# A change to a kernel

A Trainium2 kernel in raw Bass. Each change is traced through the code before it is run; then its result is given, and at the end why.

## The inputs

The reference program's inputs, by name, type and shape:

~~~text
x: float32 [6250, 256]
src: int32 [200000]
dst: int32 [200000]
edge_attr_16: float32 [200000, 16]
L0_gnn_W1: float32 [256, 256]
L0_gnn_att_src1: float32 [8, 32]
L0_gnn_att_dst1: float32 [8, 32]
L0_gnn_W_e1: float32 [16, 256]
L0_gnn_att_e1: float32 [8, 32]
L0_gnn_b1: float32 [256]
L0_gnn_W2: float32 [256, 256]
L0_gnn_att_src2: float32 [8, 32]
L0_gnn_att_dst2: float32 [8, 32]
L0_gnn_W_e2: float32 [16, 256]
L0_gnn_att_e2: float32 [8, 32]
L0_gnn_b2: float32 [256]
L1_gnn_W: float32 [256, 256]
L1_gnn_att_src: float32 [8, 32]
L1_gnn_att_dst: float32 [8, 32]
L1_gnn_bias: float32 [256]
L1_gnn_W_res: float32 [256, 256]
L1_gnn_ln1_g: float32 [256]
L1_gnn_ln1_b: float32 [256]
L1_gnn_ln2_g: float32 [256]
L1_gnn_ln2_b: float32 [256]
L1_gnn_ffn_w1: float32 [256, 1024]
L1_gnn_ffn_b1: float32 [1024]
L1_gnn_ffn_w2: float32 [1024, 256]
L1_gnn_ffn_b2: float32 [256]
~~~

## The kernel

This version passes the check below. Parts that the changes do not touch are left out, as marked.

~~~python
import numpy as np
import concourse.bass as bass
from concourse import mybir
from contextlib import ExitStack
F32 = mybir.dt.float32
I32 = mybir.dt.int32
BF16 = mybir.dt.bfloat16
ALU = mybir.AluOpType
ACT = mybir.ActivationFunctionType
AX = mybir.AxisListType
ENG = mybir.EngineType
N, E, F, H, C, ED = 6250, 200000, 256, 8, 32, 16
P = 128
HX = C + 1
ROW = H * HX
MSG = ROW + H
WINDOWS = -(-N // P)
TILES = WINDOWS + WINDOWS % 2
PAIRS = TILES // 2
CHUNKS = max(c for c in range(1, 6) if PAIRS % c == 0)
NP = TILES * P
G = 16
J = 2
S = G // J
STEP = J * P
STEP_BITS = STEP.bit_length() - 1
BLOCKS = -(-E // P)
STEPS = -(-(-(-E // STEP) + WINDOWS) // S) * S
T = STEPS * J
MACROS = T // G
NC = -(-T // P)
TP = NC * P
PAD_BLOCK = -(-E // STEP) * J
NB = PAD_BLOCK + J
REC = 2 * P + 4
SLOTS = 3
TAB = 5 * G + 1
# ... lines 38 to 41 left out
KT = F // P
# ... lines 43 to 46 left out
RANK_AFTER = {ready_macro(i): i for i in range(WINDOWS)}
assert len(RANK_AFTER) == WINDOWS
DUOS = -(-WINDOWS // 2)
def duo_ranks(k):
    return range(2 * k, min(2 * k + 2, WINDOWS))
# ... lines 52 to 57 stand in the diff
    def inc(self, ins):
        ins.then_inc(self.sem, 1)
        self.k += 1
        return self.k
    def wait(self, eng, k=None):
        eng.wait_ge(self.sem, self.k if k is None else k)
def build(nc, A, out):
    with ExitStack() as ctx:
        def sb(name, shape, dt=F32):
            return ctx.enter_context(nc.sbuf_tensor(name, shape, dt))
        def phase(run, *args):
            sems = []
            def sem(name):
                sems.append(nc.alloc_semaphore(name=name))
                return sems[-1]
            run(nc, sem, *args)
            nc.clear_and_free_semaphores(sems)
            nc.all_engine_barrier()
        d = {}
        d["htab"] = [nc.dram_tensor(f"htab{l}", [NP, ROW], F32).ap() for l in range(3)]
        d["x1"] = nc.dram_tensor("x1_dram", [NP, F], F32).ap()
        d["res"] = nc.dram_tensor("res_dram", [NP, F], F32).ap()
        d["nd"] = nc.dram_tensor("nd_dram", [TP, P], BF16).ap()
        d["link"] = nc.dram_tensor("link_dram", [TP, H, P + 1], F32).ap()
        d["ends"] = nc.dram_tensor("ends_dram", [3, TP + 2], F32).ap()
        d["tab"] = nc.dram_tensor("tab_dram", [MACROS, TAB], F32).ap()
        m = {}
        m["acc"] = sb("acc", [P, TILES, MSG])
        m["a_dst3"] = [sb("a_dst3_0", [P, TILES, 3, H], BF16)]
        m["e_self"] = sb("e_self", [P, TILES, H])
        m["ident"] = sb("ident", [P, P])
        m["iota"] = sb("iota", [P, P])
        m["pidx"] = sb("pidx", [P, 1])
        m["npidx"] = sb("npidx", [P, 1])
        m["src_t"] = sb("src_t", [P, TP], I32)
        m["nd_t"] = sb("nd_t", [P, TP])
        m["flag_t"] = sb("flag_t", [P, TP], BF16)
        m["of"] = sb("of", [33, STEPS], I32)
        m["n_of"] = sb("n_of", [1, TILES], I32)
        m["headsel"] = sb("headsel", [P, H])
        m["headsel_t"] = sb("headsel_t", [H, P])
        m["ones8"] = sb("ones8", [H, P])
        m["block"] = sb("block", [P, G])
        m["fb1"] = sb("fb1", [P, FT])
        m["cols"] = sb("cols", [P, 5, KT])
# ... lines 103 to 108 stand in the diff
            m["a_dst3"].append(sb_early("a_dst3_1", [P, TILES, 3, H], BF16))
            m["wx"] = [sb_early(f"wx{l}", [P, KT, ROW + H]) for l in range(3)]
            m["wres"] = sb_early("wres", [P, KT, F])
# ... lines 112 to 132 stand in the diff
        we_raw = sb("we_raw", [P, 2, F])
        we = sb("we", [P, 2, H])
        mask = sb("mask", [P, G // 2, H])
        ones = sb("ones", [P, P])
# ... lines 137 to 143 stand in the diff
        row_f = sb("row_f", [W, 2])
        rows = sb("rows", [W, 2, REC], I32)
        cut = sb("cut", [W, 2])
# ... lines 147 to 152 left out
        key = sb("key", [W, 1])
        diag = sb("diag", [W, 2, W])
        less = sb("less", [W, W])
        rank = sb("rank", [W, 1])
        first = sb("first", [W, 1])
        jfirst = sb("jfirst", [W, 1])
        jlast = sb("jlast", [W, 1])
# ... lines 160 to 172 stand in the diff
        link = sb("link", [P, NC, P + 1])
        srcf = sb("srcf", [P, NC, P])
        ends = sb("ends", [P, 3, NC])
        zeros = sb("zeros", [P, ROW])
        bias1 = sb("bias1", [1, 3, F])
        ends_t = sb("ends_t", [3 * NC, P])
        fr = sb("fr", [MACROS, 5, G])
# ... lines 180 to 198 stand in the diff
                sp.dma_start(m["wres"][:, :, :], A["L1_gnn_W_res"].rearrange("(k p) c -> p k c", p=P)
                             ).then_inc(w_in, 16)
                sp.dma_start(m["b2"][:, :], A["L0_gnn_b2"].partition_broadcast(P)).then_inc(w_in, 16)
                sp.dma_start(m["fb1"][:, :], A["ffn_b1_cols"]).then_inc(w_in, 16)
                for i, a in enumerate(("b1_cols", "g1_cols", "e1_cols", "g2_cols", "e2_cols")):
                    sp.dma_start(m["cols"][:, i, :], A[a]).then_inc(w_in, 16)
                for i, a in enumerate(("L1_gnn_bias", "L1_gnn_ln2_b", "L1_gnn_ffn_b2")):
                    sp.dma_start(bias1[:, i, :], A[a].rearrange("(a c) -> a c", a=1)).then_inc(w_in, 16)
                sp.wait_ge(const, 1)
                for t in (d["htab"][1], d["htab"][2]):
# ... lines 209 to 234 stand in the diff
                def own(ins, n=[0]):
                    n[0] += 1
                    ins.then_inc(pool_own, 1)
                    pool.wait_ge(pool_own, n[0])
                own(pool.iota(thr[:, :], pattern=[[P, 2]], base=0, channel_multiplier=P,
                              allow_small_or_imprecise_dtypes=True))
                pool.memset(ones[:, :], 1.0).then_inc(thr_ready, 1)
                own(pool.memset(m["ident"][:, :], 0.0))
                own(pool.affine_select(out=m["ident"][:, :], in_=m["ident"][:, :], compare_op=ALU.not_equal, fill=1.0,
                                       base=0, pattern=[[-1, P]], channel_multiplier=1))
# ... lines 245 to 270 left out
                own(pool.affine_select(out=m["block"][:, :], in_=m["block"][:, :], compare_op=ALU.is_ge, fill=0.0,
                                       base=0, pattern=[[-H, G]], channel_multiplier=1))
                own(pool.affine_select(out=m["block"][:, :], in_=m["block"][:, :], compare_op=ALU.is_ge, fill=0.0,
                                       base=H - 1, pattern=[[H, G]], channel_multiplier=-1))
                own(pool.memset(mask[:, :, :], 1.0))
                own(pool.affine_select(out=mask[:, :, :], in_=mask[:, :, :], compare_op=ALU.is_ge, fill=0.0,
                                       base=0, pattern=[[-ED, G // 2], [0, H]], channel_multiplier=1))
                own(pool.affine_select(out=mask[:, :, :], in_=mask[:, :, :], compare_op=ALU.is_ge, fill=0.0,
                                       base=ED - 1, pattern=[[ED, G // 2], [0, H]], channel_multiplier=-1))
                pool.sem_inc(const, 1)
                pool.wait_ge(idx_ready, 2)
                pool.nop(nofuse=True)
                for c in range(NC):
# ... lines 284 to 291 stand in the diff
                V = nc.vector
# ... lines 293 to 309 stand in the diff
                ch.inc(V.tensor_scalar(edge_i[:, 1:2], edge[:, 1:2], 1.0, None, ALU.subtract))
                then(V.tensor_tensor(full[:, :], edge[:, 1:2], edge[:, 0:1], ALU.is_gt))
                then(V.tensor_scalar(blk_i[:, :], edge_i[:, :], STEP_BITS, None, ALU.arith_shift_right))
                then(V.tensor_copy(blk[:, :], blk_i[:, :]))
                then(V.scalar_tensor_tensor(steps[:, :], blk[:, 1:2], 1.0, blk[:, 0:1], ALU.add, ALU.subtract))
                then(V.tensor_tensor(steps[:, :], steps[:, :], full[:, :], ALU.mult))
                dve.wait_ge(const, 1)
                then(V.scalar_tensor_tensor(key[:, :], steps[:, :], 64.0, m["pidx"][0:W, :], ALU.mult, ALU.add))
                ch.inc(V.tensor_scalar(diag[:, 0, :], m["ident"][0:W, 0:W], key[:, 0:1], None, ALU.mult))
# ... lines 319 to 359 stand in the diff
                ch.inc(V.tensor_copy(srcf[:, :, :], recs[:, :, 0:P]))
                then(V.tensor_tensor(ne[:, :, :], recs[:, :, P:2 * P], recs[:, :, P + 1:2 * P + 1], ALU.not_equal))
                then(V.reduce_sum(ends[:, 2, :], ne[:, :, 0:P - 1], axis=AX.X))
                dve.sem_inc(tr_ready, 1)
# ... lines 364 to 382 stand in the diff
                tabs = tab[:, 1:TAB].rearrange("p (a t) -> p a t", a=5)
                ch.inc(V.memset(tab[:, 0:1], 0.0))
                ch.inc(V.tensor_scalar(tabs[:, 2:4, :], xx[:, :, :], 1.0, BIG, ALU.subtract, ALU.mult))
                ch.inc(V.tensor_copy(tabs[:, 4, :], xx[:, 0, :]))
                then(V.tensor_scalar(f[:, 4, :], f[:, 4, :], 0.0, None, ALU.is_equal))
                then(V.tensor_tensor(xx[:, :, :], xx[:, :, :], f[:, 4, :].unsqueeze(1).to_broadcast([MACROS, 2, G]),
# ... lines 389 to 552 stand in the diff
                    ch.wait(dve)
# ... lines 554 to 559 stand in the diff
    W = MSG if l == 2 else ROW
    dl_in = sem("dl_in" + n_)
    ea_in = [sem(f"ea_in{b}" + n_) for b in range(2)]
    link_in = [sem(f"link_in{b}" + n_) for b in range(2)]
    tab_in = [sem(f"tab_in{b}" + n_) for b in range(2)]
    gathered = [sem(f"gathered{k}" + n_) for k in range(SLOTS)]
    (onehot_t_ready, onehot_ready, pre_ready, alpha_ready, turned, ends_ready, ends_t, carry_ready, carried, max_ready,
     max_back, zeros_ready, diff_ready, shift_ready, exp_ready, den_ready, rr_ready, weighted, summed, added, own, act_own) = (
        sem(k + n_) for k in ("onehot_t_ready", "onehot_ready", "pre_ready", "alpha_ready", "turned", "ends_ready",
# ... lines 569 to 571 left out
     proj_used, x1_ready, x1_out, res_mm, res_ready, res_out) = (
        sem(k + n_) for k in ("x_in", "x_used", "y_ready", "var_ready", "sd_ready", "scale_ready", "h_ready", "h_tr",
                              "h_t_ready", "proj", "row_ready", "row_out", "proj_used", "x1_ready", "x1_out",
                              "res_mm", "res_ready", "res_out"))
    (own_in, own_used, res_in, res_used, x1_in, dm_ready, f_ready, on_ready, o_tr, o_t_ready, o_t_used, up, gelu,
     down, sum_ready, var2_ready, sd2_ready, scale2_ready, out_ready, stored, w_in, fb_mm, fold_ready) = (
# ... lines 578 to 593 left out
    with ExitStack() as ctx:
        def sb(name, shape, dt=F32):
            return ctx.enter_context(nc.sbuf_tensor(name + n_, shape, dt))
# ... lines 597 to 601 left out
        link = sb("link", [P, 2, P + 1])
        tab = sb("tab", [H, 2, TAB])
# ... lines 604 to 620 left out
            h_t = sb("h_t", [P, KT, P])
            row = sb("row", [P, ROW])
# ... lines 623 to 628 left out
            h_in = sb("h_in", [P, F])
# ... lines 630 to 641 left out
            diag = sb("diag", [P, KT, P])
# ... lines 643 to 652 left out
            on = sb("on", [P, F])
# ... lines 654 to 677 left out
        with nc.Block() as block:
            @block.sync
            def _(sp):
                def load_macro(M):
# ... lines 682 to 687 left out
                    if has_ea:
                        _, at = nc.values_load_multi_w_load_instructions(
# ... lines 690 to 692 left out
                        for s in range(S):
                            t = s * J
                            q = t % (G // 2) * ED
                            sp.dma_start(ea[q:q + J * ED, b, t // (G // 2), :],
                                         A["ea_b"][bass.ds(at[s], J), :, :].rearrange("j d e -> (j d) e")
# ... lines 698 to 703 stand in the diff
                        sp.wait_ge(carry_ready, M - 1)
                    sp.dma_start(tab[:, b, :], d["tab"][M, :].partition_broadcast(H)).then_inc(tab_in[b], 16)
                def load_x(i):
                    if i >= 1:
                        sp.wait_ge(x_used, i)
                    sp.dma_start(x_buf[:, :], node_rows(A["x"], node_window(ENG.SP, i))).then_inc(x_in, 16)
                def store_nodes(i):
# ... lines 711 to 714 left out
                    sp.wait_ge(row_ready, i + 1)
                    sp.dma_start(node_rows(d["htab"][l + 1], n), row[:, :]).then_inc(row_out, 16)
# ... lines 717 to 763 left out
            def _(pool):
                for M in range(MACROS):
                    if M >= SLOTS:
                        pool.wait_ge(summed, (M - SLOTS + 1) * S)
                        pool.nop(nofuse=True)
                    for t in range(G):
                        at = M * G + t
                        pool.indirect_dma_start(
                            out=gbuf[:, M % SLOTS, t, 0:ROW], out_offset=None, in_=d["htab"][l],
                            in_offset=bass.IndirectOffsetOnAxis(ap=m["src_t"][:, at:at + 1], axis=0),
                        ).then_inc(gathered[M % SLOTS], 16)
# ... lines 775 to 1150 left out
            def _(dve):
# ... lines 1152 to 1154 left out
                def then(ins):
                    ch.inc(ins)
                    ch.wait(dve)
# ... lines 1158 to 1212 left out
                    V.tensor_scalar(drops[:, :], m["ident"][0:H, 0:H], drop[:, 0:1], tab[:, b, 4 * G + 1:4 * G + 2],
                                    ALU.mult, ALU.mult).then_inc(carry_ready, 1)
# ... lines 1215 to 1285 left out
                        V.tensor_scalar(diag[:, k, :], m["ident"][:, :], m["cols"][:, 3, k:k + 1], None, ALU.mult)
                        last = V.tensor_scalar(w1[:, k, :], w1[:, k, :], m["cols"][:, 3, k:k + 1], None, ALU.mult)
# ... lines 1288 to 1348 left out
                def body(M, ns, w):
# ... lines 1350 to 1407 left out
                            last_sums(i)
                    to(8)
# ... lines 1410 to 1415 stand in the diff
                then(V.memset(run_max[:, :, :], -BIG))
                then(V.tensor_scalar(tails[:, 0, 0:1], block16[:, 0:1], -BIG, None, ALU.mult))
# ... lines 1418 to 1451 left out
    A = {k: nc.dram_tensor(f"in_{k}", v.shape, mybir.dt.from_np(v.dtype), kind="ExternalInput").ap()
         for k, v in arrays.items()}
# ... lines 1454 to 1457 left out
~~~

## The check

Each version is built for the chip and then run in the instruction-level simulator with its race detector on. The run must end, and the outputs must be finite and agree with the reference within bounds. A version can fail by a data race, a semaphore race, a deadlock, NaN or inf, wrong values, a read of memory that it has not written, or a refusal by the build. The simulator fills memory that was never written with NaN and refuses most reads of bytes that still belong to an earlier tile.

## Change 1, to the kernel above

~~~diff
--- before.py
+++ after.py
@@ -52,6 +52,7 @@
 UP_AT = {ready_macro(duo_ranks(k)[-1]) + 3: k for k in range(DUOS)}
 DOWN_AT = {M + 1: k for M, k in UP_AT.items()}
 SUM_AT = {M + 2: k for M, k in UP_AT.items()}
+ORDERS_AT, COLUMNS_AT, SEL_AT, TURN_AT = 2, 4, 8, 16
 class Chain:
     def __init__(self, sem):
         self.sem, self.k = sem, 0
@@ -103,6 +104,7 @@
         m["brow2"] = sb("brow2", [1, F])
         m["ones1"] = sb("ones1", [1, P])
         psum = ctx.enter_context(nc.psum_tensor("psum", [P, 8, 512], F32))
+        m["link_out"] = [nc.alloc_semaphore(name=f"link_out{i}") for i in range(2)]
         with ExitStack() as early:
             def sb_early(name, shape, dt=F32):
                 return early.enter_context(nc.sbuf_tensor(name, shape, dt))
@@ -112,21 +114,35 @@
             m["webd"] = sb_early("webd", [P, 2, G // 2, H])
             m["b2"] = sb_early("b2", [P, F])
             m["brow"] = sb_early("brow", [1, ROW + H + F])
-            phase(setup, A, m, d, psum)
-            phase(nodes_in, A, m, d, psum)
+            phase(start, A, m, d, psum)
             for l in range(2):
                 phase(edges, A, m, d, psum, l)
         phase(edges, A, m, d, psum, 2, out)
-def setup(nc, sem, A, m, d, psum):
-    (w_in, first_in, const, thr_ready, row_in, to_pe, ps_done, idx_ready, recs_in, rows_ready, rows_out, link_out, ends_back,
-     tab_ready, tab_out, tr_ready, tr_done, tr_used, w_ready, sel_ready, dv, pool_own) = (
-        sem(k + "_s") for k in ("w_in", "first_in", "const", "thr_ready", "row_in", "to_pe", "ps_done", "idx_ready",
-                                "recs_in", "rows_ready", "rows_out", "link_out", "ends_back", "tab_ready", "tab_out", "tr_ready",
-                                "tr_done", "tr_used", "w_ready", "sel_ready", "dve", "pool"))
+def load_pair(dram, i):
+    return dram[i * 2 * P:(i + 1) * 2 * P, :].rearrange("(b p) c -> p b c", p=P)
+def start(nc, sem, A, m, d, psum):
+    chunk_in = [sem(f"x_in{c}") for c in range(CHUNKS)]
+    row_out = [sem(f"row_out{b}_s") for b in range(2)]
+    (w0_in, w_in, first_in, const, thr_ready, row_in, to_pe, ps_done, idx_ready, recs_in, ends_ready, ends_out, nd_ready,
+     nd_out, link_ready, ends_back, tab_ready, tab_out, tr_ready, tr_done, tr_used, w0_ready, w_ready, sel_ready, dv,
+     pool_own) = (
+        sem(k + "_s") for k in ("w0_in", "w_in", "first_in", "const", "thr_ready", "row_in", "to_pe", "ps_done",
+                                "idx_ready", "recs_in", "ends_ready", "ends_out", "nd_ready", "nd_out", "link_ready",
+                                "ends_back", "tab_ready", "tab_out", "tr_ready", "tr_done", "tr_used", "w0_ready",
+                                "w_ready", "sel_ready", "dve", "pool"))
+    (act_ready, h_tr, h_t_ready, proj, row_ready, adst_ready) = (
+        sem(k + "_s") for k in ("act_ready", "h_tr", "h_t_ready", "proj", "row_ready", "adst_ready"))
     W = WINDOWS
+    per = PAIRS // CHUNKS
+    link_out = m["link_out"]
     with ExitStack() as ctx:
         def sb(name, shape, dt=F32):
             return ctx.enter_context(nc.sbuf_tensor(name + "_s", shape, dt))
+        x_all = m["acc"][:, :, :].rearrange("p t c -> p (t c)")[:, 0:TILES * F].rearrange("p (t c) -> p t c", c=F)
+        h_in = sb("h_in", [P, 2, F])
+        h_t = sb("h_t", [P, 2, KT, P])
+        row = sb("row", [P, 2, 2, ROW])
+        a_dst = sb("a_dst", [P, TILES, H])
         w_raw = sb("w_raw", [P, 3, KT, F])
         att = sb("att", [P, 8, F])
         prod = sb("prod", [P, KT, F])
@@ -137,7 +153,6 @@
         iota_t = sb("iota_t", [W, TP])
         col_t = sb("col_t", [P, NC])
         firsts = sb("firsts", [W, BLOCKS], I32)
-        junk = sb("junk", [W, BLOCKS])
         thr = sb("thr", [W, 2])
         cnt = sb("cnt", [W, 2])
         row_i = sb("row_i", [W, 2], I32)
@@ -160,13 +175,11 @@
         cb = sb("cb", [W, 1])
         cw = sb("cw", [W, 1])
         is_rank = sb("is_rank", [W, TILES])
-        ge = sb("ge", [W, TP])
         inn = sb("inn", [W, TP])
         inb = sb("inb", [W, TP])
         idx = sb("idx", [P, NC], I32)
         base = sb("base", [P, NC])
         recs = sb("recs", [P, NC, REC], I32)
-        tmp = sb("tmp", [W, 1])
         nd = sb("nd", [P, NC, P])
         nd16 = sb("nd16", [P, NC, P], BF16)
         ne = sb("ne", [P, NC, P])
@@ -180,19 +193,34 @@
         tab = sb("tab", [MACROS, TAB])
         xx = sb("xx", [MACROS, 2, G])
         pads = sb("pads", [1, 1])
-        WL = 3 + 8 + 2 * (G // 2) + 1 + 1 + 1 + 5 + 3 + 4
+        WL = 2 + 6 + 2 * (G // 2) + 1 + 1 + 1 + 5 + 3 + 4
         GROUPS = -(-NC // 4)
+        psI = psum[:, 4, :]
+        cuts = [(0, min(512, STEPS)), (min(512, STEPS), STEPS)]
         with nc.Block() as block:
             @block.sync
             def _(sp):
-                sp.dma_start(firsts[:, :], A["first_dst"][0:BLOCKS].partition_broadcast(W)).then_inc(first_in, 16)
-                for l, w in enumerate(("L0_gnn_W1", "L0_gnn_W2", "L1_gnn_W")):
-                    sp.dma_start(w_raw[:, l, :, :], A[w].rearrange("(k p) c -> p k c", p=P)).then_inc(w_in, 16)
                 atts = ("L0_gnn_att_src1", "L0_gnn_att_dst1", "L0_gnn_att_src2", "L0_gnn_att_dst2",
                         "L1_gnn_att_src", "L1_gnn_att_dst", "L0_gnn_att_e1", "L0_gnn_att_e2")
-                for i, a in enumerate(atts):
-                    sp.dma_start(att[:, i, :], A[a].rearrange("h c -> (h c)").partition_broadcast(P)
-                                 ).then_inc(w_in, 16)
+                def load_att(i):
+                    return sp.dma_start(att[:, i, :], A[atts[i]].rearrange("h c -> (h c)").partition_broadcast(P))
+                def load_w(l, w):
+                    return sp.dma_start(w_raw[:, l, :, :], A[w].rearrange("(k p) c -> p k c", p=P))
+                def load_x(c):
+                    n = TILES // CHUNKS
+                    sp.dma_start(x_all[:, c * n:(c + 1) * n, :],
+                                 A["x"][c * n * P:(c + 1) * n * P, :].rearrange("(t p) c -> p t c", p=P)
+                                 ).then_inc(chunk_in[c], 16)
+                sp.dma_start(firsts[:, :], A["first_dst"][0:BLOCKS].partition_broadcast(W)).then_inc(first_in, 16)
+                load_w(0, "L0_gnn_W1").then_inc(w0_in, 16)
+                for i in range(2):
+                    load_att(i).then_inc(w0_in, 16)
+                for c in range(CHUNKS):
+                    load_x(c)
+                for l, w in ((1, "L0_gnn_W2"), (2, "L1_gnn_W")):
+                    load_w(l, w).then_inc(w_in, 16)
+                for i in range(2, 8):
+                    load_att(i).then_inc(w_in, 16)
                 for l, w in enumerate(("L0_gnn_W_e1", "L0_gnn_W_e2")):
                     for s in range(G // 2):
                         sp.dma_start(we_raw[ED * s:ED * s + ED, l, :], A[w]).then_inc(w_in, 16)
@@ -209,26 +237,28 @@
                     sp.dma_start(t[WINDOWS * P:NP, :], zeros[:, :]).then_inc(w_in, 16)
                 for t in (d["x1"], d["res"]):
                     sp.dma_start(t[WINDOWS * P:NP, :], zeros[:, 0:F]).then_inc(w_in, 16)
-                sp.wait_ge(rows_ready, 1)
+                sp.wait_ge(ends_ready, 1)
                 for a in range(3):
                     sp.dma_start(d["ends"][a, 1:TP + 1].rearrange("(c p) -> c p", p=P),
-                                 ends_t[a * NC:(a + 1) * NC, :]).then_inc(rows_out, 16)
-                sp.dma_start(d["ends"][1:2, 0:1], pads[:, :]).then_inc(rows_out, 16)
-                sp.dma_start(d["ends"][0:1, TP + 1:TP + 2], pads[:, :]).then_inc(rows_out, 16)
-                sp.wait_ge(rows_ready, 2)
-                sp.dma_start(d["nd"].rearrange("(c p) e -> p c e", p=P), nd16[:, :, :]).then_inc(rows_out, 16)
-                sp.wait_ge(rows_ready, 3)
+                                 ends_t[a * NC:(a + 1) * NC, :]).then_inc(ends_out, 16)
+                sp.dma_start(d["ends"][1:2, 0:1], pads[:, :]).then_inc(ends_out, 16)
+                sp.dma_start(d["ends"][0:1, TP + 1:TP + 2], pads[:, :]).then_inc(ends_out, 16)
+                sp.wait_ge(nd_ready, 1)
+                sp.dma_start(d["nd"].rearrange("(c p) e -> p c e", p=P), nd16[:, :, :]).then_inc(nd_out, 16)
+                sp.wait_ge(ends_out, 16 * 5)
+                for i, (r, at) in enumerate(((0, 1), (0, 2), (1, 0), (1, 1), (2, 1))):
+                    sp.dma_start(fr[:, i, :], d["ends"][r, at:at + T].rearrange("(m t) -> m t", t=G)
+                                 ).then_inc(ends_back, 16)
+                sp.wait_ge(link_ready, 1)
                 for c in range(NC):
+                    if c == 4:
+                        sp.wait_ge(tab_ready, 1)
+                        sp.dma_start(d["tab"], tab[:, :]).then_inc(tab_out, 16)
                     sp.dma_start(d["link"][c * P:(c + 1) * P, :, :],
-                                 link[:, c, :].unsqueeze(1).to_broadcast([P, H, P + 1])).then_inc(link_out, 16)
-                sp.wait_ge(rows_out, 16 * 6)
-                for i, (row, at) in enumerate(((0, 1), (0, 2), (1, 0), (1, 1), (2, 1))):
-                    sp.dma_start(fr[:, i, :], d["ends"][row, at:at + T].rearrange("(m t) -> m t", t=G)
-                                 ).then_inc(ends_back, 16)
-                sp.wait_ge(tab_ready, 1)
-                sp.dma_start(d["tab"], tab[:, :]).then_inc(tab_out, 16)
+                                 link[:, c, :].unsqueeze(1).to_broadcast([P, H, P + 1])
+                                 ).then_inc(link_out[min(c, 1)], 16)
                 sp.wait_ge(tab_out, 16)
-                sp.wait_ge(link_out, 16 * NC)
+                sp.wait_ge(nd_out, 16)
                 sp.wait_ge(w_in, 16 * WL)
             @block.gpsimd
             def _(pool):
@@ -284,8 +314,6 @@
                     pool.indirect_dma_start(
                         out=recs[:, c, :], out_offset=None, in_=A["recs"],
                         in_offset=bass.IndirectOffsetOnAxis(ap=idx[:, c:c + 1], axis=0)).then_inc(recs_in, 16)
-                pool.memset(m["acc"][:, :, :], 0.0).then_inc(const, 1)
-                pool.wait_ge(const, 3)
             @block.vector
             def _(dve):
                 ch = Chain(dv)
@@ -293,17 +321,30 @@
                 def then(ins):
                     ch.inc(ins)
                     ch.wait(dve)
+                def weights(l):
+                    for k in range(KT):
+                        raw = w_raw[:, l, k, :]
+                        heads = m["wx"][l][:, k, 0:ROW].rearrange("p (h x) -> p h x", x=HX)
+                        ch.inc(V.tensor_copy(heads[:, :, 0:C], raw.rearrange("p (h c) -> p h c", c=C)))
+                        for q in range(2):
+                            then(V.tensor_tensor(prod[:, q, :], raw, att[:, 2 * l + q, :], ALU.mult))
+                            to = (heads[:, :, C:HX].rearrange("p h o -> p (h o)") if q == 0
+                                  else m["wx"][l][:, k, ROW:ROW + H])
+                            then(V.reduce_sum(to, prod[:, q, :].rearrange("p (h c) -> p h c", c=C), axis=AX.X))
                 dve.wait_ge(thr_ready, 1)
                 then(V.tensor_scalar(thr[:, 0:1], ones[0:W, 0:1], thr[:, 0:1], None, ALU.mult))
                 dve.wait_ge(first_in, 16)
                 for q in range(2):
-                    then(V.tensor_scalar(junk[:, :], firsts[:, :], thr[:, q:q + 1], 0.0, ALU.is_lt, ALU.add,
+                    then(V.tensor_scalar(inn[:, 0:BLOCKS], firsts[:, :], thr[:, q:q + 1], 0.0, ALU.is_lt, ALU.add,
                                          accum_out=cnt[:, q:q + 1]))
                 then(V.tensor_scalar(row_f[:, :], cnt[:, :], 1.0, 0.0, ALU.subtract, ALU.max))
                 V.tensor_copy(row_i[:, :], row_f[:, :]).then_inc(idx_ready, 1)
+                dve.wait_ge(w0_in, 16 * 3)
+                weights(0)
+                dve.sem_inc(w0_ready, 1)
                 dve.wait_ge(row_in, 32)
                 for q in range(2):
-                    then(V.tensor_scalar(junk[:, 0:P], rows[:, q, P:2 * P], thr[:, q:q + 1], 0.0, ALU.is_lt, ALU.add,
+                    then(V.tensor_scalar(inn[:, 0:P], rows[:, q, P:2 * P], thr[:, q:q + 1], 0.0, ALU.is_lt, ALU.add,
                                          accum_out=cut[:, q:q + 1]))
                 then(V.scalar_tensor_tensor(edge[:, :], row_f[:, :], float(P), cut[:, :], ALU.mult, ALU.add))
                 ch.inc(V.tensor_copy(edge_i[:, 0:1], edge[:, 0:1]))
@@ -319,41 +360,47 @@
                 then(V.tensor_scalar(diag[:, 1, :], m["ident"][0:W, 0:W], steps[:, 0:1], None, ALU.mult))
                 dve.sem_inc(to_pe, 1)
                 dve.wait_ge(ps_done, 1)
-                then(V.tensor_scalar(less[:, :], psum[0:W, 0, 0:W], key[:, 0:1], 0.0, ALU.is_lt, ALU.add,
+                then(V.tensor_scalar(less[:, :], psI[0:W, 0:W], key[:, 0:1], 0.0, ALU.is_lt, ALU.add,
                                      accum_out=rank[:, 0:1]))
                 ch.inc(V.tensor_scalar(is_rank[:, :], m["iota"][0:W, 0:TILES], rank[:, 0:1], None, ALU.is_equal))
-                then(V.tensor_tensor(less[:, :], less[:, :], psum[0:W, 0, W:2 * W], ALU.mult))
+                then(V.tensor_tensor(less[:, :], less[:, :], psI[0:W, W:2 * W], ALU.mult))
                 then(V.reduce_sum(first[:, :], less[:, :], axis=AX.X))
                 ch.inc(V.tensor_scalar(jfirst[:, :], first[:, :], float(J), None, ALU.mult))
                 ch.inc(V.tensor_scalar(jlast[:, :], first[:, :], steps[:, 0:1], float(J), ALU.add, ALU.mult))
                 ch.inc(V.tensor_scalar(cb[:, :], blk[:, 0:1], first[:, 0:1], float(J), ALU.subtract, ALU.mult))
                 then(V.tensor_scalar(cw[:, :], m["pidx"][0:W, :], float(WINDOWS), None, ALU.subtract))
                 ch.inc(V.tensor_scalar(cb[:, :], cb[:, :], float(PAD_BLOCK), None, ALU.subtract))
-                then(V.tensor_scalar(ge[:, :], iota_t[:, :], jfirst[:, 0:1], None, ALU.is_ge))
-                then(V.scalar_tensor_tensor(inn[:, :], iota_t[:, :], jlast[:, 0:1], ge[:, :], ALU.is_lt, ALU.mult))
+                then(V.tensor_scalar(inb[:, :], iota_t[:, :], jfirst[:, 0:1], None, ALU.is_ge))
+                then(V.scalar_tensor_tensor(inn[:, :], iota_t[:, :], jlast[:, 0:1], inb[:, :], ALU.is_lt, ALU.mult))
                 then(V.scalar_tensor_tensor(inb[:, :], iota_t[:, :], cb[:, 0:1], inn[:, :], ALU.add, ALU.mult))
                 dve.sem_inc(to_pe, 1)
+                dve.wait_ge(w_in, 16 * WL)
+                weights(1)
                 dve.wait_ge(ps_done, 2)
-                then(V.tensor_scalar(idx[:, :], psum[:, 0, NC:2 * NC], float(PAD_BLOCK), None, ALU.add))
+                then(V.tensor_scalar(idx[:, :], psI[:, NC:2 * NC], float(PAD_BLOCK), None, ALU.add))
                 dve.sem_inc(idx_ready, 1)
-                ch.inc(V.tensor_scalar(base[:, :], psum[:, 0, 0:NC], float(WINDOWS), float(P), ALU.add, ALU.mult))
-                ch.inc(V.tensor_copy(m["n_of"][:, :], psum[0:1, 0, 64:64 + TILES]))
+                ch.inc(V.tensor_scalar(base[:, :], psI[:, 0:NC], float(WINDOWS), float(P), ALU.add, ALU.mult))
+                ch.inc(V.tensor_copy(m["n_of"][:, :], psI[0:1, 64:64 + TILES]))
                 dve.wait_ge(ps_done, 3)
-                for c in range(4):
-                    a, b = 512 * c, min(512 * c + 512, T)
-                    ch.inc(V.tensor_scalar(m["of"][0:1, a // J:b // J], psum[0:1, 1 + c, 0:b - a:J], float(WINDOWS), None,
+                for c, (a, b) in enumerate(cuts):
+                    ch.inc(V.tensor_scalar(m["of"][0:1, a:b], psum[0:1, 5 + c, 0:b - a], float(WINDOWS), None, ALU.add))
+                    ch.inc(V.tensor_scalar(m["of"][32:33, a:b], psum[32:33, 5 + c, 0:b - a], float(PAD_BLOCK), None,
                                            ALU.add))
-                dve.wait_ge(ps_done, 4)
-                for c in range(4):
-                    a, b = 512 * c, min(512 * c + 512, T)
-                    q = 1 + c if c == 3 else 5 + c
-                    ch.inc(V.tensor_scalar(m["of"][32:33, a // J:b // J], psum[32:33, q, 0:b - a:J], float(PAD_BLOCK),
-                                           None, ALU.add))
                 ch.wait(dve)
                 dve.sem_inc(tr_used, 1)
+                weights(2)
+                dve.wait_ge(const, 2)
+                for l in range(2):
+                    then(V.tensor_tensor(prod[:, l, :], we_raw[:, l, :], att[:, 6 + l, :], ALU.mult))
+                    then(V.reduce_sum(we[:, l, :], prod[:, l, :].rearrange("p (h c) -> p h c", c=C), axis=AX.X))
+                    then(V.tensor_tensor(m["webd"][:, l, :, :], mask[:, :, :],
+                                         we[:, l, :].unsqueeze(1).to_broadcast([P, G // 2, H]), ALU.mult))
+                dve.sem_inc(w_ready, 1)
                 ch.inc(V.memset(pads[:, :], -1.0))
                 ch.inc(V.memset(link[:, :, 0:1], 0.0))
                 ch.inc(V.memset(link[:, :, P:P + 1], 0.0))
+                ch.inc(V.tensor_tensor(m["brow2"][:, :], bias1[:, 1, :], bias1[:, 2, :], ALU.add))
+                then(V.memset(m["ones1"][:, :], 1.0))
                 dve.wait_ge(recs_in, 16 * NC)
                 ch.inc(V.tensor_copy(ends[:, 0, :], recs[:, :, P]))
                 ch.inc(V.tensor_copy(ends[:, 1, :], recs[:, :, 2 * P - 1]))
@@ -364,19 +411,19 @@
                 then(V.tensor_tensor(nd[:, :, :], base[:, :].unsqueeze(2).to_broadcast([P, NC, P]),
                                      recs[:, :, P:2 * P], ALU.subtract))
                 dve.sem_inc(tr_ready, 1)
-                dve.wait_ge(ps_done, 6)
-                V.tensor_copy(ends_t[:, :], psum[0:3 * NC, 1, 0:P]).then_inc(rows_ready, 1)
                 then(V.tensor_copy(nd16[:, :, :], nd[:, :, :]))
-                dve.sem_inc(rows_ready, 1)
+                dve.sem_inc(nd_ready, 1)
                 then(V.tensor_scalar(link[:, :, 1:P], ne[:, :, 0:P - 1], -BIG, None, ALU.mult))
-                dve.sem_inc(rows_ready, 1)
+                dve.sem_inc(link_ready, 1)
+                dve.wait_ge(ps_done, 5)
+                V.tensor_copy(ends_t[:, :], psI[0:3 * NC, 0:P]).then_inc(ends_ready, 1)
                 for g in range(GROUPS):
                     n = min(4, NC - 4 * g) * P
                     cols = slice(512 * g, 512 * g + n)
                     dve.wait_ge(tr_done, g + 1)
-                    V.tensor_copy(m["src_t"][:, cols], psum[:, 2 + 3 * (g % 2), 0:n])
-                    V.tensor_copy(m["nd_t"][:, cols], psum[:, 3 + 3 * (g % 2), 0:n])
-                    V.tensor_copy(m["flag_t"][:, cols], psum[:, 4 + 3 * (g % 2), 0:n]).then_inc(tr_used, 1)
+                    V.tensor_copy(m["src_t"][:, cols], psum[:, 5, 0:n])
+                    V.tensor_copy(m["nd_t"][:, cols], psum[:, 6, 0:n])
+                    V.tensor_copy(m["flag_t"][:, cols], psum[:, 7, 0:n]).then_inc(tr_used, 1)
                 dve.wait_ge(ends_back, 16 * 5)
                 f = fr
                 then(V.tensor_tensor(xx[:, :, :], f[:, 0:2, :], f[:, 2:4, :], ALU.is_equal))
@@ -389,164 +436,15 @@
                                      ALU.mult))
                 then(V.tensor_scalar(tabs[:, 0:2, :], xx[:, :, :], 1.0, BIG, ALU.subtract, ALU.mult))
                 dve.sem_inc(tab_ready, 1)
-                dve.wait_ge(w_in, 16 * WL)
-                for l in range(3):
-                    for k in range(KT):
-                        raw = w_raw[:, l, k, :]
-                        heads = m["wx"][l][:, k, 0:ROW].rearrange("p (h x) -> p h x", x=HX)
-                        ch.inc(V.tensor_copy(heads[:, :, 0:C], raw.rearrange("p (h c) -> p h c", c=C)))
-                        for q in range(2):
-                            then(V.tensor_tensor(prod[:, q, :], raw, att[:, 2 * l + q, :], ALU.mult))
-                            to = (heads[:, :, C:HX].rearrange("p h o -> p (h o)") if q == 0
-                                  else m["wx"][l][:, k, ROW:ROW + H])
-                            then(V.reduce_sum(to, prod[:, q, :].rearrange("p (h c) -> p h c", c=C), axis=AX.X))
-                dve.wait_ge(const, 2)
-                for l in range(2):
-                    then(V.tensor_tensor(prod[:, l, :], we_raw[:, l, :], att[:, 6 + l, :], ALU.mult))
-                    then(V.reduce_sum(we[:, l, :], prod[:, l, :].rearrange("p (h c) -> p h c", c=C), axis=AX.X))
-                    then(V.tensor_tensor(m["webd"][:, l, :, :], mask[:, :, :],
-                                         we[:, l, :].unsqueeze(1).to_broadcast([P, G // 2, H]), ALU.mult))
-                dve.sem_inc(w_ready, 1)
-                dve.wait_ge(ps_done, 7)
-                ch.inc(V.tensor_copy(m["brow"][:, 0:ROW + H], psum[0:1, 0, 0:ROW + H]))
-                ch.inc(V.tensor_tensor(m["brow"][:, ROW + H:], psum[0:1, 1, 0:F], bias1[:, 0, :], ALU.add))
-                ch.inc(V.tensor_tensor(m["brow2"][:, :], bias1[:, 1, :], bias1[:, 2, :], ALU.add))
+                dve.wait_ge(ps_done, 6)
+                ch.inc(V.tensor_copy(m["brow"][:, 0:ROW + H], psum[0:1, 5, 0:ROW + H]))
+                ch.inc(V.tensor_tensor(m["brow"][:, ROW + H:], psum[0:1, 6, 0:F], bias1[:, 0, :], ALU.add))
                 for k in range(KT):
                     ch.inc(V.tensor_scalar(m["wx"][2][:, k, :], m["wx"][2][:, k, :], m["cols"][:, 1, k:k + 1], None,
                                            ALU.mult))
                     ch.inc(V.tensor_scalar(m["wres"][:, k, :], m["wres"][:, k, :], m["cols"][:, 1, k:k + 1], None,
                                            ALU.mult))
-                then(V.memset(m["ones1"][:, :], 1.0))
-            @block.scalar
-            def _(act):
-                act.wait_ge(ps_done, 5)
-                nc.scalar.activation(m["headsel"][:, :], psum[:, 0, 128:128 + H], ACT.Copy).then_inc(sel_ready, 1)
-            @block.tensor
-            def _(pe):
-                M = nc.tensor
-                pe.wait_ge(to_pe, 1)
-                M.matmul(psum[0:W, 0, 0:2 * W], ones[0:W, 0:W], diag[:, :, :].rearrange("p a b -> p (a b)")
-                         ).then_inc(ps_done, 1)
-                pe.wait_ge(to_pe, 2)
-                for c in range(NC):
-                    M.matmul(psum[:, 0, c:c + 1], inn[:, c * P:(c + 1) * P], cw[:, :])
-                for c in range(NC):
-                    M.matmul(psum[:, 0, NC + c:NC + c + 1], inb[:, c * P:(c + 1) * P], ones[0:W, 0:1])
-                M.matmul(psum[0:1, 0, 64:64 + TILES], m["pidx"][0:W, :], is_rank[:, :]).then_inc(ps_done, 1)
-                for c in range(4):
-                    a, b = 512 * c, min(512 * c + 512, T)
-                    last = M.matmul(psum[0:1, 1 + c, 0:b - a], cw[:, :], inn[:, a:b])
-                last.then_inc(ps_done, 1)
-                for c in range(4):
-                    a, b = 512 * c, min(512 * c + 512, T)
-                    q = 1 + c if c == 3 else 5 + c
-                    if c == 3:
-                        pe.wait_ge(idx_ready, 2)
-                    last = M.matmul(psum[32:33, q, 0:b - a], ones[0:W, 0:1], inb[:, a:b])
-                last.then_inc(ps_done, 1)
-                pe.wait_ge(const, 2)
-                pe.wait_ge(tr_used, 1)
-                M.transpose(psum[:, 0, 128:128 + H], m["headsel_t"][:, :], m["ident"][0:H, 0:H]).then_inc(ps_done, 1)
-                pe.wait_ge(tr_ready, 1)
-                M.transpose(psum[0:3 * NC, 1, 0:P], ends[:, :, :].rearrange("p a c -> p (a c)"), m["ident"][:, :]
-                            ).then_inc(ps_done, 1)
-                pe.wait_ge(tr_ready, 2)
-                for g in range(GROUPS):
-                    if g >= 2:
-                        pe.wait_ge(tr_used, g)
-                    for a, tile in enumerate((srcf, nd, ne)):
-                        for c in range(4 * g, min(4 * g + 4, NC)):
-                            at = (c - 4 * g) * P
-                            last = M.transpose(psum[:, 2 + a + 3 * (g % 2), at:at + P], tile[:, c, :],
-                                               m["ident"][:, :])
-                    last.then_inc(tr_done, 1)
-                pe.wait_ge(w_ready, 1)
-                pe.wait_ge(sel_ready, 1)
-                for k in range(KT):
-                    M.matmul(psum[0:1, 0, 0:ROW + H], m["cols"][:, 2, k:k + 1], m["wx"][2][:, k, :],
-                             start=k == 0, stop=k == KT - 1)
-                for k in range(KT):
-                    last = M.matmul(psum[0:1, 1, 0:F], m["cols"][:, 2, k:k + 1], m["wres"][:, k, :],
-                                    start=k == 0, stop=k == KT - 1)
-                last.then_inc(ps_done, 1)
-def load_pair(dram, i):
-    return dram[i * 2 * P:(i + 1) * 2 * P, :].rearrange("(b p) c -> p b c", p=P)
-def nodes_in(nc, sem, A, m, d, psum):
-    chunk_in = [sem(f"x_in{c}") for c in range(CHUNKS)]
-    row_out = [sem(f"row_out{b}_n") for b in range(2)]
-    (act_ready, h_tr, h_t_ready, proj, row_ready, proj_used, own) = (
-        sem(k + "_n") for k in ("act_ready", "h_tr", "h_t_ready", "proj", "row_ready", "proj_used", "dve"))
-    per = PAIRS // CHUNKS
-    with ExitStack() as ctx:
-        def sb(name, shape, dt=F32):
-            return ctx.enter_context(nc.sbuf_tensor(name + "_n", shape, dt))
-        x_all = sb("x_all", [P, TILES, F])
-        h_in = sb("h_in", [P, 2, F])
-        h_t = sb("h_t", [P, 2, KT, P])
-        row = sb("row", [P, 2, 2, ROW])
-        a_dst = sb("a_dst", [P, TILES, H])
-        with nc.Block() as block:
-            @block.sync
-            def _(sp):
-                n = TILES // CHUNKS
-                for c in range(CHUNKS):
-                    sp.dma_start(x_all[:, c * n:(c + 1) * n, :],
-                                 A["x"][c * n * P:(c + 1) * n * P, :].rearrange("(t p) c -> p t c", p=P)
-                                 ).then_inc(chunk_in[c], 16)
-                for i in range(PAIRS):
-                    sp.wait_ge(row_ready, i + 1)
-                    sp.dma_start(load_pair(d["htab"][0], i), row[:, i % 2, :, :]).then_inc(row_out[i % 2], 16)
-                for b in range(2):
-                    sp.wait_ge(row_out[b], 16 * ((PAIRS + 1 - b) // 2))
-            @block.scalar
-            def _(act):
-                def activations(i):
-                    act.wait_ge(chunk_in[i // per], 16)
-                    if i >= 1:
-                        act.wait_ge(h_tr, 2 * i)
-                    nc.scalar.activation(h_in[:, :, :], x_all[:, 2 * i:2 * i + 2, :], ACT.Relu).then_inc(act_ready, 1)
-                activations(0)
-                for i in range(PAIRS):
-                    for b in range(2):
-                        act.wait_ge(h_tr, i * 2 + b + 1)
-                        if i >= 1:
-                            act.wait_ge(proj, i * 2 + b - 1)
-                        nc.scalar.activation(h_t[:, b, :, :], psum[:, b, 0:F].rearrange("p (k n) -> p k n", k=KT),
-                                             ACT.Copy).then_inc(h_t_ready, 1)
-                    if i + 1 < PAIRS:
-                        activations(i + 1)
-                    act.wait_ge(proj, i * 2 + 2)
-                    if i >= 2:
-                        act.wait_ge(row_out[i % 2], i // 2 * 16)
-                    nc.scalar.activation(row[:, i % 2, :, :], psum[:, 2:4, 0:ROW], ACT.Copy).then_inc(row_ready, 1)
-            @block.tensor
-            def _(pe):
-                for i in range(PAIRS):
-                    pe.wait_ge(act_ready, i + 1)
-                    for b in range(2):
-                        if i >= 1:
-                            pe.wait_ge(h_t_ready, i * 2 + b - 1)
-                        for k in range(KT):
-                            last = nc.tensor.transpose(psum[:, b, k * P:(k + 1) * P], h_in[:, b, k * P:(k + 1) * P],
-                                                       m["ident"][:, :])
-                        last.then_inc(h_tr, 1)
-                    for b in range(2):
-                        pe.wait_ge(h_t_ready, i * 2 + b + 1)
-                        if b == 0 and i >= 1:
-                            pe.wait_ge(row_ready, i)
-                            pe.wait_ge(proj_used, i)
-                        for k in range(KT):
-                            last = nc.tensor.matmul(psum[:, 2 + b, 0:ROW + H], h_t[:, b, k, :], m["wx"][0][:, k, :],
-                                                    start=k == 0, stop=k == KT - 1)
-                        last.then_inc(proj, 1)
-            @block.vector
-            def _(dve):
-                ch = Chain(own)
-                V = nc.vector
-                for i in range(PAIRS):
-                    dve.wait_ge(row_ready, i + 1)
-                    V.tensor_copy(a_dst[:, 2 * i:2 * i + 2, :], psum[:, 2:4, ROW:ROW + H]).then_inc(proj_used, 1)
-                dve.wait_ge(proj_used, PAIRS)
+                dve.wait_ge(adst_ready, PAIRS)
                 a, a3 = a_dst[:, :, :], m["a_dst3"][0]
                 for q in range(3):
                     ch.inc(V.tensor_copy(a3[:, :, q, :], a))
@@ -554,6 +452,116 @@
                     if q < 2:
                         ch.inc(V.tensor_tensor(a, a, a3[:, :, q, :], ALU.subtract))
                         ch.wait(dve)
+            @block.scalar
+            def _(act):
+                X = nc.scalar
+                def activations(i):
+                    act.wait_ge(chunk_in[i // per], 16)
+                    if i >= 1:
+                        act.wait_ge(h_tr, 2 * i)
+                    X.activation(h_in[:, :, :], x_all[:, 2 * i:2 * i + 2, :], ACT.Relu).then_inc(act_ready, 1)
+                activations(0)
+                for i in range(PAIRS):
+                    for b in range(2):
+                        act.wait_ge(h_tr, i * 2 + b + 1)
+                        if i >= 1:
+                            act.wait_ge(proj, i * 2 + b - 1)
+                        X.activation(h_t[:, b, :, :], psum[:, b, 0:F].rearrange("p (k n) -> p k n", k=KT), ACT.Copy
+                                     ).then_inc(h_t_ready, 1)
+                    if i + 1 < PAIRS:
+                        activations(i + 1)
+                    act.wait_ge(proj, i * 2 + 2)
+                    if i >= 2:
+                        act.wait_ge(row_out[i % 2], i // 2 * 16)
+                    X.activation(row[:, i % 2, :, :], psum[:, 2:4, 0:ROW], ACT.Copy).then_inc(row_ready, 1)
+                    X.activation(a_dst[:, 2 * i:2 * i + 2, :], psum[:, 2:4, ROW:ROW + H], ACT.Copy
+                                 ).then_inc(adst_ready, 1)
+                    if i == SEL_AT:
+                        act.wait_ge(ps_done, 4)
+                        X.activation(m["headsel"][:, :], psI[:, 128:128 + H], ACT.Copy).then_inc(sel_ready, 1)
+                    act.wait_ge(row_ready, i + 1)
+                    act.dma_start(load_pair(d["htab"][0], i), row[:, i % 2, :, :]).then_inc(row_out[i % 2], 16)
+                for b in range(2):
+                    act.wait_ge(row_out[b], 16 * ((PAIRS + 1 - b) // 2))
+            @block.tensor
+            def _(pe):
+                M = nc.tensor
+                def nodes(i):
+                    pe.wait_ge(act_ready, i + 1)
+                    for b in range(2):
+                        if i >= 1:
+                            pe.wait_ge(h_t_ready, i * 2 + b - 1)
+                        for k in range(KT):
+                            last = M.transpose(psum[:, b, k * P:(k + 1) * P], h_in[:, b, k * P:(k + 1) * P],
+                                               m["ident"][:, :])
+                        last.then_inc(h_tr, 1)
+                    for b in range(2):
+                        pe.wait_ge(h_t_ready, i * 2 + b + 1)
+                        if b == 0 and i >= 1:
+                            pe.wait_ge(adst_ready, i)
+                        for k in range(KT):
+                            last = M.matmul(psum[:, 2 + b, 0:ROW + H], h_t[:, b, k, :], m["wx"][0][:, k, :],
+                                            start=k == 0, stop=k == KT - 1)
+                        last.then_inc(proj, 1)
+                def orders():
+                    pe.wait_ge(to_pe, 1)
+                    M.matmul(psI[0:W, 0:2 * W], ones[0:W, 0:W], diag[:, :, :].rearrange("p a b -> p (a b)")
+                             ).then_inc(ps_done, 1)
+                def columns():
+                    pe.wait_ge(to_pe, 2)
+                    for c in range(NC):
+                        M.matmul(psI[:, c:c + 1], inn[:, c * P:(c + 1) * P], cw[:, :])
+                    for c in range(NC):
+                        M.matmul(psI[:, NC + c:NC + c + 1], inb[:, c * P:(c + 1) * P], ones[0:W, 0:1])
+                    M.matmul(psI[0:1, 64:64 + TILES], m["pidx"][0:W, :], is_rank[:, :]).then_inc(ps_done, 1)
+                def step_tables():
+                    for c, (a, b) in enumerate(cuts):
+                        M.matmul(psum[0:1, 5 + c, 0:b - a], cw[:, :], inn[:, a * J:b * J:J])
+                        last = M.matmul(psum[32:33, 5 + c, 0:b - a], ones[0:W, 0:1], inb[:, a * J:b * J:J])
+                    last.then_inc(ps_done, 1)
+                def selector():
+                    pe.wait_ge(const, 2)
+                    pe.wait_ge(tr_used, 1)
+                    M.transpose(psI[:, 128:128 + H], m["headsel_t"][:, :], m["ident"][0:H, 0:H]).then_inc(ps_done, 1)
+                def turn_ends():
+                    pe.wait_ge(tr_ready, 1)
+                    M.transpose(psI[0:3 * NC, 0:P], ends[:, :, :].rearrange("p a c -> p (a c)"), m["ident"][:, :]
+                                ).then_inc(ps_done, 1)
+                def turn_group(g):
+                    pe.wait_ge(tr_ready, 2)
+                    pe.wait_ge(tr_used, g + 1)
+                    for a, tile in enumerate((srcf, nd, ne)):
+                        for c in range(4 * g, min(4 * g + 4, NC)):
+                            at = (c - 4 * g) * P
+                            last = M.transpose(psum[:, 5 + a, at:at + P], tile[:, c, :], m["ident"][:, :])
+                    last.then_inc(tr_done, 1)
+                def bias_rows():
+                    pe.wait_ge(w_ready, 1)
+                    pe.wait_ge(tr_used, GROUPS + 1)
+                    for k in range(KT):
+                        M.matmul(psum[0:1, 5, 0:ROW + H], m["cols"][:, 2, k:k + 1], m["wx"][2][:, k, :],
+                                 start=k == 0, stop=k == KT - 1)
+                    for k in range(KT):
+                        last = M.matmul(psum[0:1, 6, 0:F], m["cols"][:, 2, k:k + 1], m["wres"][:, k, :],
+                                        start=k == 0, stop=k == KT - 1)
+                    last.then_inc(ps_done, 1)
+                pe.wait_ge(const, 1)
+                pe.wait_ge(w0_ready, 1)
+                for i in range(PAIRS):
+                    nodes(i)
+                    if i == ORDERS_AT:
+                        orders()
+                    if i == COLUMNS_AT:
+                        columns()
+                        step_tables()
+                    if i == SEL_AT:
+                        selector()
+                    if i == TURN_AT:
+                        turn_ends()
+                    if TURN_AT <= i < TURN_AT + GROUPS:
+                        turn_group(i - TURN_AT)
+                    if i == TURN_AT + GROUPS:
+                        bias_rows()
 def edges(nc, sem, A, m, d, psum, l, out=None):
     n_ = f"_e{l}"
     has_ea = l < 2
@@ -698,6 +706,10 @@
                                          ).then_inc(ea_in[b], 16)
                     if M >= 2:
                         sp.wait_ge(max_ready, M - 1)
+                    if l == 0 and M == 0:
+                        sp.wait_ge(m["link_out"][0], 16)
+                    if l == 0 and M == P // G:
+                        sp.wait_ge(m["link_out"][1], 16 * (NC - 1))
                     sp.dma_start(link[:, b, :], d["link"][M * G:(M + 1) * G, :, :].rearrange("t h e -> (t h) e")
                                  ).then_inc(link_in[b], 16)
                     if M >= 2:
@@ -1410,6 +1422,8 @@
                     if M == 0 and l == 2:
                         fold()
                     return w_next
+                if l == 0:
+                    ch.inc(V.memset(m["acc"][:, :, :], 0.0))
                 if l < 2:
                     V.memset(zeros[:, :], 0.0).then_inc(zeros_ready, 1)
                 ch.inc(V.memset(tails[:, :, 0:1], 0.0))
~~~

### Trace

1. The hunks, in diff order.
 - Constants `ORDERS_AT, COLUMNS_AT, SEL_AT, TURN_AT = 2, 4, 8, 16`.
 - `m["link_out"]`: two semaphores that outlive the phases.
 - `setup` and `nodes_in` merge into `start`. `x_all` becomes a view of `m["acc"]`; `h_in`, `h_t`, `row`, `a_dst` join; `junk`, `ge`, `tmp` go.
 - SP: new load order, `w0_in`, WL reduced, `ends_out`/`nd_out` split, link stores on `link_out`, whose end wait is removed.
 - Pool: the `acc` memset and the `const` 3 wait go.
 - DVE: `weights(l)` is spread out; setup PSUM reads move to bank 4 (`psI`) and banks 5 to 7.
 - ACT: `a_dst` copy, row stores, `headsel` at pair 8. PE: setup work sits between pairs.
 - `edges`: two `link_out` waits on SP and an `acc` memset on DVE.

2. Sizes. WINDOWS 49, TILES 50, PAIRS 25, CHUNKS 5, BLOCKS 1563, STEPS 832, T = TP = 1664, NC 13, GROUPS 4. `x_all` needs 50*256 = 12800 floats per partition; `acc` has 50*272 = 13600. It fits. Start space: `h_in` 2048 + `h_t` 2048 + `row` 4224 + `a_dst` 1600 = 9920 bytes added, `junk` 6252 + `ge` 6656 + `tmp` removed. Setup's footprint shrinks.

3. Weight counts. `w0_in` gets W1 and two atts: 48, matched by `wait_ge(w0_in, 16 * 3)`. `w_in` loses exactly those three: 3+8 becomes 2+6, and every other term stays. DVE waits for the full 16*WL before `weights(1)`. Some of those DMAs come after SP's `const` 1 wait, and Pool's `const` increments precede its `idx_ready` 2 wait, so no cycle forms.

4. Scratch reuse. `inn[:, 0:BLOCKS]` holds 1563 of 1664 columns and is fully rewritten before PE reads it. `inb` serves as the old `ge`, is read into `inn`, then rewritten, each through `then`. `weights(1)` writes `prod` and `wx[1]` only, so PE's reads of `inn` and `inb` are undisturbed.

5. Bank 4. PE's `orders` writes it, DVE reads it after `ps_done` 1, and `columns` waits `to_pe` 2, which follows both `less` reads. `selector` waits `tr_used` 1, which follows `ch.wait(dve)` over idx, base and n_of. ACT reads columns 128:136 after `ps_done` 4. Could `turn_ends` at pair 16 collide with that read? `nodes(16)` needs `act_ready` 17, from an ACT instruction queued after the read; the Trainium skill's PSUM page calls the ScalarE queue strict FIFO, and the read is eight pairs back. DVE reads bank 4 into `ends_t` after `ps_done` 5 and bank 4 is not written again in `start`.

6. Banks 5 to 7. `cuts` are (0,512) and (512,832); `inn[:, 1024:1664:2]` gives 320 columns. Rows 0 and 32 lie in different quadrants of one bank and nothing accumulates there. Both are written before `ps_done` 3 and read after it. The values match the old stride-J reads. `turn_group(0)` waits `tr_used` 1, `turn_group(1)` waits 2, up to 4; `bias_rows` waits 5, all groups copied. DVE reads bias rows after `ps_done` 6. The `ps_done` sequence is orders 1, columns 2, steps 3, selector 4, ends 5, bias 6: it matches every wait.

7. Deadlock. At pair 2 PE waits for DVE's `to_pe` 1, and DVE does not wait for later pairs. ACT at i = 8 waits `ps_done` 4; PE runs `selector` straight after `nodes(8)`, which needs only activations issued earlier. At pair 16 PE waits `tr_ready` 1 and 2; both precede DVE's `ps_done` 5 wait. SP's `ends_ready`, `nd_ready`, `ends_back` and `link_ready` need nothing after `tab_ready`, and `tab_ready` needs only pairs through 19 and `ends_back`, which SP issues before the link loop. No cycle.

8. Node pipeline. PE's matmul for pair i waits `adst_ready` i; that copy follows the row copy on ACT, so both reads of banks 2 and 3 are done. ACT issues the store after `row_ready` i+1. At i = 2 it waits `row_out[0]` 16, at i = 24 it waits 192, from twelve earlier stores. The final waits are 13*16 and 12*16. DVE's split of `a_dst` waits `adst_ready` 25. `wx[0]` is complete before `w0_ready`, since the last `then` waits the chain.

9. `acc`. The memset in edges follows the phase barrier, so it is after ACT's last read of `x_all`. The following `then(V.memset(run_max...))` waits a chain count that includes it, so DVE's later additions see zeros. Consumers on other engines lie in left-out lines.

10. Link in DRAM. Chunk 0 covers rows 0 to 127, macros 0 to 7; M = 0 waits `link_out[0]` 16. From M = 8, SP waits 16*12 on `link_out[1]`, the total of chunks 1 to 12. Both are full counts on semaphores that no phase clears. The DRAM read is ordered.

11. Link in SBUF. `link_s` belongs to `start`'s ExitStack, and SP now ends on `tab_out`, `nd_out` and `w_in` only. Can edges tiles be written over `link_s` while chunks 4 to 12 are still read? The DMA page says one DMA's completion says nothing of another's, so `tab_out` does not cover them. An overlap needs an edges tile at those bytes, written before macro 8's wait.

12. Placement, if allocation stacks in printed order: h_in to a_dst 9920, w_raw through ones about 19260, iota_t to firsts 12960, rows and small tiles about 2750, is_rank, inn, inb 13512, idx, base, recs 13624, nd, nd16, ne 16640. `link_s` starts near 88.7 KB into the phase area and ends near 95.4 KB. In edges, `gbuf`, with 3*16 slots of at least 264 floats, takes about 50 KB; most other tiles are left out. Whether any reaches 88 KB, and when it is first written, cannot be formed. On time, the nine later stores, about half a megabyte each, start once `tab_ready` comes near pair 20 and run beside the last pairs. The risk stays open.

13. Weighing. Counts, banks, semaphore orders and values all close. The only open item is the unwaited SBUF source of the link stores, possible but not shown to overlap. The riskiest new access that does close is the deferred read of `d["link"]`, closed by `sp.wait_ge(m["link_out"][1], 16 * (NC - 1))`. The forecast is a pass with real doubt; a data race on `link_s` is the alternative.

Verdict before the run: it passes the check (chance of passing: 57 in 100).

### Result

The version failed with a data race.

~~~text
RaceCondition: Single-core race (core 0)
WRITE(zeros_e0) without proper synchronization with prior op READ(link_s) that updates link_out0 to 16, but this WRITE only waited on link_out0 >= 0. The prior op is SDMA packets on HWDGE queue of SP (qSPDynamicHW) engines 0,1,2,3,4,5,6,7,8,9,10,11,12,13,14,15 (#59 on engine 0).
Prior Instruction I-116 :  SP DMACopy wait:S[link_ready_s]>=1 out=[dt.float32@link_dram_set:[[129, 1024], [1, 1], [1, 129]]] in=[dt.float32@link_s_set:[[1677, 128], [0, 8], [1, 129]]] queue=qSPDynamicHW mode=Copy oob_is_err=True cce_op=AluOpType.bypass single_packet=False ant_dge_precooked=False  update:S[link_out0]+=16
Current Instruction I-57400 : DVE Memset out=[dt.float32@zeros_e0_set:[[272, 128], [1, 272]]] mode=Const constant=0  update:S[zeros_ready_e0]++1
~~~

## Trying a fix

Step 11 found this fault. The edges tile is `zeros_e0`, written by the DVE memset I-57400; the read is I-116, chunk 0 on `link_out0`, due 16, waited at 0. So all thirteen stores must finish before `start` frees `link_s`, not chunks 4 to 12 alone.

~~~diff
--- before.py
+++ after.py
@@ -260,4 +260,6 @@
                 sp.wait_ge(tab_out, 16)
                 sp.wait_ge(nd_out, 16)
+                sp.wait_ge(link_out[0], 16)
+                sp.wait_ge(link_out[1], 16 * (NC - 1))
                 sp.wait_ge(w_in, 16 * WL)
             @block.gpsimd
~~~

SP reaches the end of `start` only after 16 on `link_out[0]` and 192 on `link_out[1]`, the full counts of one and twelve stores, so the phase barrier covers every read of `link_s`, whichever engine reuses its bytes. No store waits on a later phase, so no cycle arises. The waits in `edges` stay true and harmless. The remaining risk is a hidden second fault, such as the moved `acc` memset against left-out consumers. Chance of passing: 85 in 100.

The patched version passed the check.

The run confirms the cure in the simulator; the patched version was not run on a chip. The waits last until all thirteen stores have read `link_s`, before its bytes are reused. They give up the overlap of link stores with `edges`, a part of the change, while the merged phase stays. The two `link_out` waits in `edges` become redundant, and removing them was not tested. The moved `acc` memset raised no fault.

## Why change 1 failed

The rule comes from the Trainium skill's DMA page: a DMA's own full completion increment shows that it is done. Another DMA's semaphore need not, since the two may be spread over different engines and nothing is ordered across engines. Before the change, `sp.wait_ge(link_out, 16 * NC)` held SP in `setup` until every link store was done, so the `nc.all_engine_barrier()` after the phase put all engines' later writes behind those reads.

On a chip nothing orders the memset after the store's read either, so zeros could reach the link table. How often is not run.

The trace in hindsight. Steps 11 to 13 went wrong. Step 11 asked the right question and found that `tab_out` does not cover the stores, but step 12 made the finding depend on placement and time, and step 13 forecast a pass. On the `edges` side the placement sum sized only `gbuf` and set the other tiles aside. The printed code was enough for a likely race: `link` in `start` is scoped to its `ExitStack`, the end wait is deleted, and `edges` takes fresh tiles while the printed waits on `link_out` there are on SP alone. The exact partner needs left-out declarations.

Step 11 also limited the doubt to chunks 4 to 12. Chunks 0 to 3 are issued before the `tab` store, and within one ring a later packet's write does come after an earlier packet's read, so step 11's words that one DMA's completion says nothing of another's are too broad. But the `tab` store has 104 rows and need not use all of the 16 engines that the message lists for chunk 0, so `tab_out` does not show that every read of those chunks is done. Nor must the overlapping write come before macro 8's wait, as step 11 says: it is enough that nothing orders it after that wait, which is on SP alone.

Step 12's timing remark carried no weight, since the checker asks for an ordering. Step 10's closure concerns the DRAM side and stands.

To carry over. When a change moves a DMA's completion wait past the end of the scope that owns its SBUF source, check the source's lifetime as well as the DRAM reader: every later writer of those bytes must be ordered after the DMA's read, for instance by a wait on its full count and a barrier, or the tile must keep its bytes until then.
